# A change to a kernel

A Trainium2 kernel in Tile. Each change is traced through the code before it is run; then its result is given, and at the end why.

## The inputs

From the reference program:

~~~python
kernel_name = 'mk_gnn_ffn_d4_gnn_r32_0f6aa9'
~~~

The reference program's inputs, by name, type and shape:

~~~text
x: float32 [3125, 256]
src: int32 [53125]
dst: int32 [53125]
edge_attr_64: float32 [53125, 64]
edge_type_8: int32 [53125]
L0_gnn_g0: float32 [256]
L0_gnn_b0: float32 [256]
L0_gnn_W1a: float32 [256, 256]
L0_gnn_b1a: float32 [256]
L0_gnn_g1: float32 [256]
L0_gnn_bt1: float32 [256]
L0_gnn_W1b: float32 [256, 256]
L0_gnn_b1b: float32 [256]
L0_gnn_W2a: float32 [256, 256]
L0_gnn_b2a: float32 [256]
L0_gnn_g2: float32 [256]
L0_gnn_bt2: float32 [256]
L0_gnn_W2b: float32 [256, 256]
L0_gnn_b2b: float32 [256]
L0_ffn_W_fx: float32 [256, 512]
L0_ffn_b_fx: float32 [512]
L0_ffn_W_x: float32 [256, 512]
L0_ffn_b_x: float32 [512]
L0_ffn_W_slice: float32 [64, 64]
L0_ffn_b_slice: float32 [64]
L0_ffn_W_q: float32 [64, 64]
L0_ffn_W_k: float32 [64, 64]
L0_ffn_W_v: float32 [64, 64]
L0_ffn_W_out: float32 [512, 256]
L0_ffn_b_out: float32 [256]
L0_ffn_temperature: float32 [1, 8, 1, 1]
L1_gnn_W: float32 [256, 256]
L1_gnn_att_src: float32 [4, 64]
L1_gnn_att_dst: float32 [4, 64]
L1_gnn_bias: float32 [256]
L1_gnn_lin_w: float32 [256, 256]
L1_gnn_lin_b: float32 [256]
L1_ffn_Wr: float32 [256, 8]
L1_ffn_br: float32 [8]
L1_ffn_ln_g: float32 [8, 256]
L1_ffn_ln_b: float32 [8, 256]
L1_ffn_W1: float32 [8, 256, 1024]
L1_ffn_b1: float32 [8, 1024]
L1_ffn_W2: float32 [8, 1024, 256]
L1_ffn_b2: float32 [8, 256]
L2_gnn_W1: float32 [256, 576]
L2_gnn_b1: float32 [256]
L2_gnn_W2: float32 [256, 256]
L2_gnn_b2: float32 [256]
L2_gnn_W_ih: float32 [768, 256]
L2_gnn_b_ih: float32 [768]
L2_gnn_W_hh: float32 [768, 256]
L2_gnn_b_hh: float32 [768]
L2_ffn_router_w: float32 [32, 256]
L2_ffn_router_b: float32 [32]
L2_ffn_W1: float32 [32, 256, 64]
L2_ffn_b1: float32 [32, 64]
L2_ffn_W2: float32 [32, 64, 256]
L2_ffn_b2: float32 [32, 256]
L3_gnn_basis: float32 [4, 256, 256]
L3_gnn_w_comp: float32 [8, 4]
L3_gnn_bias: float32 [256]
L3_ffn_router_w1: float32 [256, 128]
L3_ffn_router_b1: float32 [128]
L3_ffn_router_w2: float32 [128, 6]
L3_ffn_router_b2: float32 [6]
L3_ffn_expert_w1: float32 [6, 256, 256]
L3_ffn_expert_b1: float32 [6, 256]
L3_ffn_expert_w2: float32 [6, 256, 256]
L3_ffn_expert_b2: float32 [6, 256]
L3_ffn_expert_w3: float32 [6, 256, 256]
L3_ffn_expert_b3: float32 [6, 256]
~~~

## The kernel

This version passes the check below. Parts that the changes do not touch are left out, as marked.

~~~python
from contextlib import ExitStack
import concourse.bass as bass
import concourse.tile as tile
from concourse import mybir
from concourse.masks import make_identity
from concourse._compat import with_exitstack
F32 = mybir.dt.float32
F32R = mybir.dt.float32r
BF16 = mybir.dt.bfloat16
FP16 = mybir.dt.float16
I32 = mybir.dt.int32
U32 = mybir.dt.uint32
AF = mybir.ActivationFunctionType
ALU = mybir.AluOpType
AX = mybir.AxisListType
PSUM = bass.MemoryType.PSUM
DRAM = bass.MemoryType.DRAM
N = 3125
E = 53125
D = 256
P = 128
NT = 25
NP = NT * P
# ... lines 24 to 27 left out
ET = 416
EP = ET * P
# ... lines 30 to 36 stand in the diff
@with_exitstack
def graph_kernel(ctx: ExitStack, tc: tile.TileContext, a: dict, out: bass.AP):
    nc = tc.nc
    def pool_of(**kw):
        return tc.tile_pool(reuse_waits="tile", **kw)
    const = ctx.enter_context(pool_of(name="const", bufs=1))
# ... lines 43 to 53 left out
    def phase(run, nw, nv=1):
        with pool_of(name="wpool", bufs=nw) as held["w"], pool_of(name="vpool", bufs=nv) as held["v"]:
# ... lines 56 to 87 left out
    def scatter(tab, idx, src, add=True):
# ... lines 89 to 93 left out
    X = const.tile([P, NT, D], F32, name="X", tag="X")
    def load_x():
        nc.sync.dma_start(X, a["x"].rearrange("(t p) f -> p t f", p=P))
    ident = const.tile([P, P], F32, name="ident", tag="ident")
    make_identity(nc, ident)
    before = const.tile([P, P], F32, name="before", tag="before")
# ... lines 100 to 106 left out
    gids = const.tile([P, 64], F32, name="gids", tag="gids")
    nc.gpsimd.iota(gids, pattern=[[1, 64]], base=0, channel_multiplier=0,
                   allow_small_or_imprecise_dtypes=True)
# ... lines 110 to 115 left out
    ones = const.tile([P, P], F32, name="ones", tag="ones")
# ... lines 117 to 119 left out
    ident_b = const.tile([P, P], BF16, name="ident_b", tag="ident_b")
# ... lines 121 to 130 left out
    nc.gpsimd.iota(lane_f, pattern=[[1, P]], base=0, channel_multiplier=0, allow_small_or_imprecise_dtypes=True)
    number = const.tile([P, NT], F32, name="number", tag="number")
    nc.gpsimd.iota(number, pattern=[[P, NT]], base=1, channel_multiplier=1, allow_small_or_imprecise_dtypes=True)
# ... lines 134 to 136 left out
    nc.gpsimd.iota(trash, pattern=[[0, 1]], base=TRASH, channel_multiplier=1,
                   allow_small_or_imprecise_dtypes=True)
    lane_b = const.tile([P, P], BF16, name="lane_b", tag="lane_b")
    nc.gpsimd.iota(lane_b, pattern=[[1, P]], base=0, channel_multiplier=0, allow_small_or_imprecise_dtypes=True)
    iota = const.tile([P, 64], F32, name="iota", tag="iota")
    nc.gpsimd.iota(iota, pattern=[[1, 64]], base=0, channel_multiplier=0,
                   allow_small_or_imprecise_dtypes=True)
    def clear(tab, rows=None):
        w = tab.shape[1]
        if rows is not None:
            nc.sync.dma_start(tab[rows[0]:rows[1], :], zero[:, :w])
# ... lines 148 to 154 stand in the diff
        mv = sm.tile([P, NT, 2], F32, name="mv", tag=f"{tag}mv")
        for j in range(n):
            nc.vector.bn_stats(st[:, j, :], src[:, j, :])
# ... lines 158 to 165 left out
    def turn(dst, src, n, psum, tag="pT"):
# ... lines 167 to 187 left out
        row = pool.tile([P, CH * P], F32, name="row", tag="row")
        r = rowf[s]
        nc.sync.dma_start(row, bass.AP(tensor=r.tensor, offset=r.offset + c * CH * P,
                                       ap=[[0, P], [1, CH * P]]))
# ... lines 192 to 206 left out
        with pool_of(name="edge", bufs=2) as pool, pool_of(name="epsum", bufs=4, space=PSUM) as psum:
# ... lines 208 to 212 left out
                    ps = psum.tile([P, width], F32, name="ps", tag="ps")
# ... lines 214 to 226 left out
    def split(hi, lo, src, cast=None):
# ... lines 228 to 231 left out
    def put_rows(tab, idx, src, rows, add=False):
# ... lines 233 to 241 left out
    def prefix(work, v, n, name):
        s = 1
        while s < n:
            o = work.tile(list(v.shape), F32, name=name, tag=f"{name}{s % 3}")
            nc.vector.tensor_tensor(o[:, s:, :], v[:, s:, :], v[:, :n - s, :], ALU.add)
            nc.vector.tensor_copy(o[:, :s, :], v[:, :s, :])
# ... lines 248 to 270 stand in the diff
        nc.vector.tensor_tensor(out.rearrange("p n (l k) -> p n l k", k=2),
                                lane[:, :k].rearrange("p (l k) -> p l k", k=2)[:, None].to_broadcast(pair),
                                e2.unsqueeze(2).to_broadcast(pair), ALU.is_equal)
    def running(work, oh, K):
        o4 = oh.rearrange("p (b t) k -> p b t k", b=4)
        n = ECT // 4
        run = work.tile([P, 4, n, K], oh.dtype, name="run", tag="run")
# ... lines 278 to 289 left out
        half = work.tile([P, ECT, h], oh.dtype, name="half", tag="half")
# ... lines 291 to 294 left out
    def sort_edges(work, psum, state):
        key2, total, row, base, beyond, sel = (state[k] for k in ("key2", "total", "row", "base", "beyond", "sel"))
        K = 2 * NT
        def chunk(c):
            cs = slice(c * ECT, (c + 1) * ECT)
            js = slice(AT[c], AT[c] + SPAN)
            oh = work.tile([P, ECT, K], BF16, name="oh", tag="oh")
            lanes(oh, key2[:, cs, :], ECT)
            run, part = running(work, oh, K)
            g = [work.tile([P, SPAN, NT], BF16, name=f"g{k}", tag=f"g{k}") for k in range(2)]
            grid = [P, SPAN, NT]
            for k in range(2):
# ... lines 307 to 313 stand in the diff
            nc.scalar.copy(pf.rearrange("p j i -> p (j i)"), ps[:, :SPAN * NT])
            nc.vector.tensor_tensor(total[:, js, :], total[:, js, :], g[0], ALU.add)
            before_ = work.tile([P, 2, NT], F32, name="before", tag="before")
# ... lines 317 to 331 left out
            nc.vector.tensor_tensor(row[:, cs], r, o[:, 0, :], ALU.add)
        return chunk
# ... lines 334 to 340 stand in the diff
            nc.sync.dma_start(si[:, k, :].rearrange("p (c t) -> p c t", c=EC),
                              a[f"{s}_run"][0:EP].rearrange("(c p t) -> p c t", c=EC, p=P))
        eti = work.tile([P, ET], I32, name="eti", tag="eti")
        nc.sync.dma_start(eti.rearrange("p (c t) -> p c t", c=EC),
                          a["etype_run"].rearrange("(c p t) -> p c t", c=EC, p=P))
        at = work.tile([P, 2, EC], F32, name="at", tag="at")
        for c in range(EC):
            nc.vector.memset(at[:, 0, c:c + 1], float(AT[c]))
            nc.vector.memset(at[:, 1, c:c + 1], float(FROM[c]))
        total = keep.tile([P, NT, NT], BF16, name="total", tag="total")
# ... lines 351 to 358 stand in the diff
            return v.rearrange("p (c t) -> p c t", c=EC)
        first = by_chunk(dt)[:, :, 0]
# ... lines 361 to 368 left out
        et = state["et"]
        nc.vector.tensor_copy(et, eti)
        row = state["row"]
        sel = keep.tile([P, EC, 2, SPAN], BF16, name="sel", tag="sel")
# ... lines 373 to 380 left out
        base = state["base"]
        beyond = state["beyond"]
        bad = work.tile([P, ET], F32, name="bad", tag="bad")
        nc.vector.tensor_single_scalar(bad, rel, 1.0, op=ALU.is_gt)
        nc.vector.scalar_tensor_tensor(bad, rel, 0.0, bad, op0=ALU.is_lt, op1=ALU.max)
        nc.vector.tensor_tensor(by_chunk(rel), by_chunk(dt), at[:, 0, :].unsqueeze(2).to_broadcast([P, EC, ECT]), ALU.subtract)
# ... lines 387 to 392 stand in the diff
        nc.vector.tensor_scalar(beyond, st, -1.0, float(NT - P * NS_ - FAR), op0=ALU.mult, op1=ALU.add)
        nc.vector.tensor_tensor(beyond, beyond, bad, ALU.mult)
        nc.vector.tensor_scalar(beyond, beyond, float(FAR), None, op0=ALU.add)
        def rest():
            nx = work.tile([P, ET], I32, name="nx", tag="si")
            nc.sync.dma_start(by_chunk(nx), a["dst_run"][1:EP + 1].rearrange("(c p t) -> p c t", c=EC, p=P))
            w = work.tile([P, ET], F32, name="w", tag="bad")
            nc.vector.tensor_single_scalar(nx, nx, 7, op=ALU.arith_shift_right)
            nc.vector.tensor_copy(w, nx)
            nc.vector.tensor_tensor(w, dt, w, ALU.is_gt)
            nc.vector.tensor_reduce(doubt[:, 3:4], w, AX.X, ALU.max)
            lob = work.tile([P, ET], BF16, name="lob", tag="hi")
            nc.vector.tensor_copy(lob, lo[:, 1, :])
            nc.sync.dma_start(drow[0, 0:EP].rearrange("(c p t) -> p c t", c=EC, p=P), by_chunk(lob))
            tail = work.tile([P, WT], F32, name="tail", tag="tail")
            nc.vector.memset(tail, 0.0)
# ... lines 409 to 434 stand in the diff
        nc.sync.dma_start(rec[:, :, 4:RE], a["attr_run"].rearrange("(c p t) f -> c p t f", c=EC, p=P)[c, :, t:t + EH])
        return rec
    def send_edges(rec, c, state):
        for t in range(c * ECT, (c + 1) * ECT):
            s = put_rows(etab, state["row"][:, t:t + 1], rec[:, t, :], NS_ * P)
            tc.declare_no_dep(s.ins, group="edges", reason="distinct rows")
            tc.declare_no_dep(s.ins, group="ends", reason="rows of other targets")
# ... lines 442 to 448 stand in the diff
    def turn_split(dst, src, n, psum, tag="pT"):
# ... lines 450 to 456 left out
    def split_weight(pool, work, src, name):
        n = src.shape[1]
        raw = work.tile([P, KC, n], F32, name="raw", tag=f"raw{n}")
        nc.sync.dma_start(raw, src.rearrange("(c p) n -> p c n", p=P))
        w = halves(pool, [P, KC, n], name)
        split(*w, raw)
        return w
    def split_row(pool, work, src, name):
        n = src.shape[1]
        raw = work.tile([2, n], F32, name="rawr", tag=f"rawr{n}")
        nc.sync.dma_start(raw, bass.AP(tensor=src.tensor, offset=src.offset, ap=[[0, 2], [1, n]]))
# ... lines 468 to 474 left out
    def batch_scale(st, g, b, n=1):
# ... lines 476 to 494 left out
        st = pool.tile([P, KC, 7, 6], F32, name="x0s", tag="x0s")
# ... lines 496 to 522 left out
    def count_block(work, psum, g, i, A):
        t, n = GRP[g]
        pa = psum.tile([P, 512], F32, name="pa", tag="pa")
        v = ends.rearrange("p (j i) k d -> p j i k d", i=SL)
        o = work.tile([P, 2, 5, P], BF16, name="oab", tag="oab")
        own = t <= i < t + n
        for k in range(2):
            lanes(o[:, k, :n, :], v[:, t:t + n, i, k, :], n)
            if own:
                lanes(o[:, k, n:n + 1, :], v[:, i, NT:SL, k, :], 1)
        for j in range(n):
            pairs = [(o[:, 0, j, :], o[:, 1, j, :])]
            if i == t + j:
                pairs += [(ident_b, ident_b), (o[:, 0, n, :], o[:, 1, n, :])]
# ... lines 537 to 542 stand in the diff
        for i in range(NT):
            A = block(i)
            for m in range(KC):
                for k in range(2):
                    mm = nc.tensor.matmul(pz[m][:, :n * P], lhsT=u[k][:, i, m * P:(m + 1) * P], rhs=A,
                                          start=(i == 0 and k == 0), stop=(i == NT - 1 and k == 1))
        for m in range(KC):
            nc.scalar.activation(zT[:, m, t * P:(t + n) * P], pz[m][:, :n * P], AF.Identity, bias=bias[:, m:m + 1])
            node_stats(st, m, g, zT)
        return mm
    def gin_hidden(pool, work, zT, st, gam, bet):
# ... lines 554 to 556 left out
        def group(t, n):
            ns = slice(t * P, (t + n) * P)
            for m in range(KC):
                nc.scalar.activation(zT[:, m, ns], zT[:, m, ns], AF.Relu, bias=sc[:, m, 1:2], scale=sc[:, m, 0:1])
            hs = halves(work, [P, KC, 512], "hz")
# ... lines 562 to 634 stand in the diff
                hidden = gin_hidden(pool, work, zT, st, v["g1"], v["bt1"])
                for t, n in GRP:
# ... lines 637 to 647 left out
            with pool_of(name="gn", bufs=1) as npool, \
# ... lines 649 to 671 stand in the diff
                with tc.issue_after(five[1].ins):
                    window_targets()
                hidden = gin_hidden(npool, work, zT, st, v["g2"], v["bt2"])
                for t, n in GRP:
                    hs = hidden(t, n)
                    for j in range(n):
                        js = slice(j * P, (j + 1) * P)
# ... lines 679 to 682 left out
    NQ, QT = 2 * NT, 10
    qtab = table("by_source", NQ * QT * P, RE)
    def empty_sources(z):
        for k in range(25):
            nc.sync.dma_start(qtab.rearrange("(p k b r) w -> p k b (r w)", p=P, k=25, r=QT)[:, k],
                              z[:, None, :].to_broadcast([P, 2, QT * RE]))
    def source_ends(s2, work):
        si = work.tile([P, 2, ET], I32, name="si2", tag="si")
        for k, s in enumerate(("src", "dst")):
            nc.sync.dma_start(si[:, k, :].rearrange("p (c t) -> p c t", c=EC),
                              a[f"{s}_run"][0:EP].rearrange("(c p t) -> p c t", c=EC, p=P))
        hi = work.tile([P, ET], I32, name="hi2", tag="hi")
        half = work.tile([P, ET], F32, name="half2", tag="bad")
        nc.vector.tensor_single_scalar(hi, si[:, 0, :], 6, op=ALU.arith_shift_right)
        nc.vector.tensor_copy(half, hi)
        nc.vector.tensor_copy(s2["key2"], half.unsqueeze(2).to_broadcast([P, ET, 2]))
        nc.vector.tensor_scalar(s2["base"], half, float(QT * P), None, op0=ALU.mult)
        nc.vector.tensor_single_scalar(hi, si[:, 0, :], 63, op=ALU.bitwise_and)
        nc.vector.tensor_copy(s2["beyond"], hi)
        nc.vector.tensor_copy(s2["et"], si[:, 1, :])
    def sort_sources(s2, pool):
        K = NQ
        total = pool.tile([P, K], F32, name="total2", tag="total2", bufs=1)
        nc.vector.memset(total, 0.0)
        def chunk(c, work, psum):
            cs = slice(c * ECT, (c + 1) * ECT)
            oh = work.tile([P, ECT, K], FP16, name="oh", tag="oh")
            lanes(oh, s2["key2"][:, cs, :], ECT)
# ... lines 711 to 717 stand in the diff
            nc.vector.tensor_tensor(run, run, part[:, 0:4, :].unsqueeze(2).to_broadcast([P, 4, ECT // 4, K]), ALU.add)
            rk = pick_sum(work, run, oh, K)
            o = work.tile([P, 2, ECT], F32, name="off", tag="off")
            nc.vector.tensor_scalar(o[:, 0, :], rk, float(QT * P), float(FAR), op0=ALU.is_ge, op1=ALU.mult)
            nc.vector.tensor_tensor(o[:, 1, :], rk, s2["base"][:, cs], ALU.add)
            nc.vector.tensor_tensor(s2["row"][:, cs], o[:, 0, :], o[:, 1, :], ALU.add)
            if c == EC - 1:
                w = work.tile([P, ET], F32, name="w2", tag="bad")
                nc.vector.tensor_copy(w, s2["row"])
# ... lines 727 to 729 left out
    def send_sources(pool, s2):
        n = 4 * EC
        recs = [record(pool, h) for h in range(2)]
        done = iter(range(n))
        def send():
            for _ in range(4):
                h = next(done)
                if h + 2 < n:
                    recs.append(record(pool, h + 2))
                hs = slice(h * EH, (h + 1) * EH)
                rec = recs[h]
                nc.gpsimd.memset(rec[:, :, 2:4], 0.0)
                nc.gpsimd.tensor_copy(rec[:, :, 0:1], s2["beyond"][:, hs].unsqueeze(2))
                nc.gpsimd.tensor_copy(rec[:, :, 1:2], s2["et"][:, hs].unsqueeze(2))
                for t in range(EH):
                    apart(put_rows(qtab, s2["row"][:, h * EH + t:h * EH + t + 1], rec[:, t, :], NQ * QT * P), id(qtab))
        return send
# ... lines 747 to 750 left out
        with pool_of(name="msg", bufs=1) as keep, pool_of(name="mw", bufs=1) as wp:
# ... lines 752 to 788 left out
                raw = wp.tile([64, D], F32, name="raw", tag="raw")
# ... lines 790 to 805 left out
                    rec = work.tile([P, QT, RE + 64], F32, name="rec", tag="rec", bufs=3)
                    nc.sync.dma_start(rec[:, :, 0:RE], qtab[h * QT * P:(h + 1) * QT * P, :].rearrange("(t p) w -> p t w", p=P))
                    g = work.tile([P, QT, D], F32, name="g", tag="g", bufs=3)
                    to = work.tile([P, QT], I32, name="to", tag="to", bufs=3)
# ... lines 810 to 816 left out
                    lo = work.tile([64, QT, P], F32R, name="lo", tag="lo")
# ... lines 818 to 824 left out
                    pa = psum.tile([64, 512], F32, name="pa", tag="pa")
                    for q in range(0, QT, 2):
                        ps = psum.tile([P, 2, D], F32, name="ps", tag="ps")
# ... lines 828 to 872 left out
        for src, places in ((be, ([(rows, 0), (rows, 2)], [(rows, 1)])), (bi, ([(rows, 3)], [(rows, 4)])),
                            (bh, ([(tail, 0)], [(tail, 1)]))):
# ... lines 875 to 917 left out
    GH = D + 8
# ... lines 919 to 926 stand in the diff
                nc.scalar.copy(r[:n, :], pt[:n, :])
                nc.sync.dma_start(erow[k, s * P:(s + n) * P].rearrange("(s r) -> s r", r=P), r[:n, :])
                yield
# ... lines 930 to 934 left out
    def window_start(j):
        return nc.values_load(starts[0:1, j:j + 1], engines=(mybir.EngineType.SP,), min_val=0, max_val=EP,
                              skip_runtime_bounds_check_because="clamped when computed")
    def window_load(out, src, r):
        nc.sync.dma_start(out, src[bass.ds(r, WT * P)].rearrange("(t p) -> p t", p=P))
    def window_targets():
        with pool_of(name="wto", bufs=1) as pool:
            to = pool.tile([P, NT, WT], I32, name="to", tag="to")
            for j in range(NT):
                window_load(to[:, j, :], a["dst_run"], window_start(j))
            at = pool.tile([P, NT, WT], F32, name="at", tag="at")
# ... lines 946 to 962 left out
        nc.vector.scalar_tensor_tensor(out, v, 0.2, v if w is None else w, op0=ALU.mult, op1=ALU.max)
    def gat_fast():
        gtab = table("gat_rows", NP, 260)
        with pool_of(name="gat", bufs=1) as pool:
            H = halves(pool, [P, NT, 260], "gh")
            A = pool.tile([P, NT, 16], F32R, name="ga", tag="ga")
            p0 = pool.tile([P, NT, 4], F32, name="p0", tag="p0")
            lane_p = pool.tile([P, 1], F32, name="lane_p", tag="lane_p")
# ... lines 971 to 977 stand in the diff
            gbias = pool.tile([P, KC], F32, name="gbias", tag="gbias")
# ... lines 979 to 1033 left out
            with pool_of(name="ge", bufs=2) as work, pool_of(name="gep", bufs=2, space=PSUM) as psum, \
# ... lines 1035 to 1043 left out
                    oD = work.tile([P, 10, P], F32, name="oD", tag="oD")
# ... lines 1045 to 1064 left out
                def by_blocks(pa, j):
                    for s0, n in GS:
# ... lines 1067 to 1072 left out
                        oD, e = target_parts(rows[1], ends[:, s:s + n, 1, :], j, n)
                        for q in range(0, n, 2):
                            ps = psum.tile([P, 2, 512], F32, name="ps", tag="ps")
# ... lines 1076 to 1078 left out
                            weighted_rows(m, ps[:, :, 0:D], ps[:, :, D:260], e[:, q:q + 2, :], 2)
                            for r in range(2):
                                nc.tensor.matmul(pa[:, :260], lhsT=oD[:, q + r, :], rhs=m[:, r, :],
# ... lines 1082 to 1088 stand in the diff
                        g = work.tile([P, 10, 260], F32, name="g", tag="g", bufs=4)
                        for t in range(n):
                            gather(g[:, t, :], gtab, idx[:, j, t0 + t:t0 + t + 1])
                        oD, e = target_parts(rows, wat[:, j, t0:t0 + n, :], j, n)
# ... lines 1093 to 1099 stand in the diff
                    hT = work.tile([P, KC, P], F32, name="hT", tag="hT")
                    for c in range(KC):
                        nc.tensor.transpose(pt[:, c, :], h[:, c * P:(c + 1) * P], ident)
# ... lines 1103 to 1107 left out
                def target(j):
                    pa = psum.tile([P, 512], F32, name="pa", tag="pa")
                    yield from (by_window if j in start else by_blocks)(pa, j)
                    if before_:
                        linear(*before_.pop())
                    h = work.tile([P, D], F32, name="h", tag="h", bufs=3)
                    nc.vector.tensor_tensor(h, H[0][:, j, 0:D].bitcast(F32), H[1][:, j, 0:D].bitcast(F32), ALU.add)
                    h3 = h.rearrange("p (h c) -> p h c", c=64)
                    nc.vector.tensor_tensor(h3, h3, p0[:, j, :].unsqueeze(2).to_broadcast([P, 4, 64]), ALU.mult)
                    nc.vector.tensor_tensor(h, pa[:, 0:D], h, ALU.add)
                    den = work.tile([P, 4], F32, name="den", tag="den")
                    nc.vector.tensor_tensor(den, pa[:, D:260], p0[:, j, :], ALU.add)
                    nc.vector.tensor_scalar(den, den, TINY, None, op0=ALU.add)
                    nc.vector.reciprocal(den, den)
                    nc.vector.tensor_tensor(h3, h3, den.unsqueeze(2).to_broadcast([P, 4, 64]), ALU.mult)
                    before_.append((j, h))
# ... lines 1124 to 1136 stand in the diff
    def tiles_of(j):
        return max(0, PER * j - SLACK), min(ET, PER * (j + 1) + SLACK)
    def edge_tiles(pool, work, psum):
        TQ = ET // 4
        raw = work.tile([TQ, 3, 4, P], I32, name="eraw", tag="eraw", bufs=1)
# ... lines 1142 to 1148 left out
        target = pool.tile([P, ET], F32, name="target", tag="target")
# ... lines 1150 to 1158 left out
        at = work.tile([P, ET], F32, name="eat", tag="eat", bufs=1)
        nc.vector.tensor_copy(at, ti)
        place = work.tile([P, ET], F32, name="eplace", tag="eplace", bufs=1)
        nc.gpsimd.iota(place, pattern=[[1, ET]], base=0, channel_multiplier=0, allow_small_or_imprecise_dtypes=True)
# ... lines 1163 to 1168 left out
        first = 6
        ttab = table("rel_t", 8 * NP, D)
        tview = ttab.rearrange("(q t p) f -> t p q f", q=8, p=P)
        with pool_of(name="rel", bufs=1) as pool:
# ... lines 1173 to 1179 left out
                raw = xp.tile([P, 8, D], F32, name="raw", tag="raw")
                nc.sync.dma_start(raw, a["L3_gnn_basis"].rearrange("(c p) n -> p c n", p=P))
                split(*bs, raw)
                wc = xp.tile([P, 4], F32, name="wc", tag="wc")
# ... lines 1184 to 1236 left out
                    oD = work.tile([P, PER + 2 * SLACK, P], F32R, name="oD", tag="oD", bufs=1)
                    lanes(oD[:, :n, :], place[:, :n, :], n)
                    pa = psum.tile([P, D], F32, name="pa", tag="pa")
# ... lines 1240 to 1246 left out
                    raw = work.tile([P, SL, 4], F32, name="raw", tag="raw")
# ... lines 1248 to 1253 left out
                    oS = work.tile([P, SL, P], FP16, name="oS", tag="oS")
# ... lines 1255 to 1262 left out
                        pc = psum.tile([P, 2, 512], F32, name="pc", tag="pc")
# ... lines 1264 to 1274 left out
                    pa = psum.tile([P, D], F32, name="pa", tag="pa")
# ... lines 1276 to 1298 left out
    def gin_general():
        W = Packed(weights("w_gin"))
        w1a, w1b = W.kmat(a["L0_gnn_W1a"]), W.kmat(a["L0_gnn_W1b"])
        w2a, w2b = W.kmat(a["L0_gnn_W2a"]), W.kmat(a["L0_gnn_W2b"])
        V = Packed(vectors("v_gin"))
        g0, b0 = V.spread(a["L0_gnn_g0"]), V.spread(a["L0_gnn_b0"])
        b1b, b2b = V.row(a["L0_gnn_b1b"]), V.row(a["L0_gnn_b2b"])
        b1a, g1, bt1 = (V.cols(a[f"L0_gnn_{k}"]) for k in ("b1a", "g1", "bt1"))
        b2a, g2, bt2 = (V.cols(a[f"L0_gnn_{k}"]) for k in ("b2a", "g2", "bt2"))
# ... lines 1308 to 1964 left out
    def moe_eight():
        E8, G, MG = 8, 256, 32
        ftab, dtab = table("e8_rows", NP, D), table("e8_out", NP, D)
        with pool_of(name="moe", bufs=1) as keep:
            with pool_of(name="moer", bufs=1, side="right") as pool, pool_of(name="moew", bufs=2, side="right") as work, \
                    pool_of(name="moep", bufs=2, space=PSUM) as psum:
                V = Packed(pool.tile([P, 512], F32, name="v", tag="v"))
# ... lines 1972 to 2041 left out
    def moe_thirty_two():
        E32, MG = 32, 56
        ftab, dtab = table("e32_rows", NP, D), table("e32_out", NP, D)
        with pool_of(name="top1", bufs=1) as keep:
            with pool_of(name="top1r", bufs=1, side="right") as pool, pool_of(name="top1w", bufs=2, side="right") as work, \
                    pool_of(name="top1p", bufs=2, space=PSUM) as psum:
                V = Packed(pool.tile([P, 512], F32, name="v", tag="v"))
# ... lines 2049 to 2093 left out
    def moe_six():
        E6, G, MG = 6, 256, 30
        ftab, dtab = table("e6_rows", NP, D), table("e6_out", NP, D)
        with pool_of(name="top2", bufs=1) as keep:
            with pool_of(name="top2r", bufs=1, side="right") as pool, pool_of(name="top2w", bufs=2, side="right") as work, \
                    pool_of(name="top2p", bufs=2, space=PSUM) as psum:
                V = Packed(pool.tile([P, 512], F32, name="v", tag="v"))
# ... lines 2101 to 2191 left out
            moe_six()
# ... lines 2193 to 2201 stand in the diff
    r = nc.values_load(flag, min_val=0, max_val=1, skip_runtime_bounds_check_because="0 or 1 as computed")
    with tc.If(r > 0):
        general()
def _laid_out(i):
    import numpy as np
    def row(v):
# ... lines 2208 to 2284 left out
~~~

## The check

Each version is built for the chip and then run in the instruction-level simulator with its race detector on. The run must end, and the outputs must be finite and agree with the reference within bounds. A version can fail by a data race, a semaphore race, a deadlock, NaN or inf, wrong values, a read of memory that it has not written, or a refusal by the build. The simulator fills memory that was never written with NaN and refuses most reads of bytes that still belong to an earlier tile. Tile gives a tile its slot at its first write; tiles of one tag take their slots in the order in which the code first writes them, while other ready work may be reordered; a deadlock over slots is found when the kernel is built.

## Change 1, to the kernel above

~~~diff
--- before.py
+++ after.py
@@ -30,7 +30,7 @@
 WT = 19
 CH = 16
 NCH = ET // CH
-GRP = [(0, 3), (3, 3), (6, 3), (9, 4), (13, 4), (17, 4), (21, 4)]
+GRP = [(0, 3), (3, 3), (6, 4), (10, 4), (14, 4), (18, 4), (22, 3)]
 KC = 2
 GW = 260
 LOW = -1.0e30
@@ -148,7 +148,7 @@
             return
         nc.sync.dma_start(tab.rearrange("(p b) w -> p b w", p=P),
                           zero[:, None, :w].to_broadcast([P, NR // P, w]))
-    doubt = const.tile([P, 7], F32, name="doubt", tag="doubt")
+    doubt = const.tile([P, 9], F32, name="doubt", tag="doubt")
     nc.vector.memset(doubt, 0.0)
     def ln_stats(src, n, tag="ln"):
         st = sm.tile([P, NT, 6], F32, name="st", tag=f"{tag}st")
@@ -248,23 +248,28 @@
             v, s = o, 2 * s
         return v
     SL = NT + 1
-    NS_ = NT * SL
+    BT = 18
+    NS_ = (BT + 2) * SL
     RE = 68
     EC, ECT = 8, ET // 8
+    BC = 6
     EH = ECT // 4
     FROM = [0, 2, 6, 9, 12, 15, 18, 21]
     SPAN = 5
     AT = [min(f, NT - SPAN) for f in FROM]
-    READY = [1, 1, 2, 4, 5, 6, 7]
+    READY = [1, 1, 3, 4, 5]
     etab = table("edges", P * NS_, 4)
     acnt = dram.tile([NT, P, NP], BF16, name="acnt", tag="acnt")
     erow = table("end_rows", 2, NS_ * P, BF16)
+    WL = 9
+    def window_tiles(j):
+        return WT if j < NT - 1 else WL
     EW = EP + WT * P
     drow = table("target_row", 1, EW, BF16)
     wat = const.tile([P, NT, WT, 2], BF16, name="wat", tag="wat")
     starts = const.tile([P, NT], I32, name="starts", tag="starts")
     TINY = 1e-16 * 1.4e-21
-    ends = const.tile([P, NS_, 2, 2], BF16, name="ends", tag="ends")
+    ends = const.tile([P, BT * SL, 2, 2], BF16, name="ends", tag="ends")
     def lanes(out, e2, n, lane=lane_b):
         k = out.shape[2]
         pair = [P, n, k // 2, 2]
@@ -307,7 +312,7 @@
                 nc.vector.tensor_tensor(g[k], sel[:, c, k, :].unsqueeze(2).to_broadcast(grid),
                                         part[:, 4, None, k * NT:(k + 1) * NT].to_broadcast(grid), ALU.mult)
             nc.vector.tensor_tensor(g[0], g[0], g[1], ALU.add)
-            ps = psum.tile([P, 512], F32, name="pfx", tag="pfx")
+            ps = psum.tile([P, 512], F32, name="pfx", tag="pa")
             chained(ps[:, :SPAN * NT], [(upper_b, g[0].rearrange("p j i -> p (j i)")),
                                         (ones_b, total[:, js, :].rearrange("p j i -> p (j i)"))])
             pf = work.tile([P, SPAN, NT], BF16, name="pf", tag="pf")
@@ -334,7 +339,7 @@
     def ends_by(pool):
         return {k: pool.tile(shape, dt, name=k, tag=k, bufs=n) for k, shape, dt, n in (
             ("key2", [P, ET, 2], BF16, 1), ("base", [P, ET], F32, 1), ("beyond", [P, ET], F32, 1), ("et", [P, ET], F32, 1),
-            ("row", [P, ET], I32, 2))}
+            ("row", [P, ET], I32, 1))}
     def edge_ends(keep, work, state):
         si = work.tile([P, 2, ET], I32, name="si", tag="si")
         for k, s in enumerate(("src", "dst")):
@@ -351,8 +356,8 @@
         nc.vector.memset(total, 0.0)
         hi = work.tile([P, 2, ET], I32, name="hi", tag="hi")
         nc.vector.tensor_single_scalar(hi, si, 7, op=ALU.arith_shift_right)
-        tl = keep.tile([P, 2, ET], F32, name="tl", tag="tl")
-        lo = keep.tile([P, 2, ET], F32, name="lo", tag="lo")
+        tl = work.tile([P, 2, ET], F32, name="tl", tag="tl")
+        lo = work.tile([P, 2, ET], F32, name="lo", tag="lo")
         nc.vector.tensor_copy(tl, hi)
         st, dt = tl[:, 0, :], tl[:, 1, :]
         def by_chunk(v):
@@ -387,6 +392,7 @@
         nc.vector.scalar_tensor_tensor(bad, rel, float(SPAN - 1), bad, op0=ALU.is_gt, op1=ALU.max)
         nc.vector.tensor_tensor(by_chunk(rel), by_chunk(dt), at[:, 1, :].unsqueeze(2).to_broadcast([P, EC, ECT]), ALU.subtract)
         nc.vector.scalar_tensor_tensor(bad, rel, 0.0, bad, op0=ALU.is_lt, op1=ALU.max)
+        nc.vector.tensor_reduce(doubt[:, 6:7], bad[:, BC * ECT:], AX.X, ALU.max)
         nc.vector.scalar_tensor_tensor(base, dt, float(SL), st, op0=ALU.mult, op1=ALU.add)
         nc.vector.scalar_tensor_tensor(base, bad, float(FAR), base, op0=ALU.mult, op1=ALU.add)
         nc.vector.tensor_tensor(bad, st, dt, ALU.is_equal)
@@ -409,26 +415,37 @@
             tb = work.tile([P, WT], BF16, name="tb", tag="tb")
             nc.vector.tensor_copy(tb, tail)
             nc.sync.dma_start(drow[0, EP:EW].rearrange("(p t) -> p t", p=P), tb)
-        def end():
-            w = work.tile([P, ET], F32, name="w", tag="bad")
-            nc.vector.tensor_copy(w, row)
-            nc.vector.tensor_reduce(doubt[:, 0:1], w, AX.X, ALU.max)
-            nc.vector.tensor_single_scalar(doubt[:, 0:1], doubt[:, 0:1], float(P * NS_), op=ALU.is_ge)
-        state.update(lo=lo, total=total, sel=sel)
-        return rest, end
-    def window_starts(work, psum, state):
-        w = work.tile([P, NT], F32, name="cw", tag="cw")
-        nc.vector.tensor_reduce(w, state["total"], AX.X, ALU.add)
-        ps = psum.tile([P, 512], F32, name="pfx", tag="pfx")
-        nc.tensor.matmul(ps[:, :NT], lhsT=ones, rhs=w, start=True, stop=True)
-        v = work.tile([P, NT, 1], F32, name="cv", tag="cv")
-        nc.vector.tensor_copy(v[:, :, 0], ps[:, :NT])
-        nc.vector.tensor_single_scalar(w, v[:, :, 0], float(WT * P), op=ALU.is_gt)
-        nc.vector.tensor_reduce(doubt[:, 4:5], w, AX.X, ALU.max)
-        run = prefix(work, v, NT, "csum")
-        nc.vector.tensor_tensor(w, run[:, :, 0], v[:, :, 0], ALU.subtract)
-        nc.vector.tensor_scalar(w, w, float(EP), None, op0=ALU.min)
-        nc.vector.tensor_copy(starts, w)
+        state.update(lo=lo, total=total, sel=sel, dt=by_chunk(dt))
+        return rest
+    def all_sent(work, row):
+        w = work.tile([P, BC * ECT], F32, name="w", tag="half")
+        nc.vector.tensor_copy(w, row[:, :BC * ECT])
+        nc.vector.tensor_reduce(doubt[:, 0:1], w, AX.X, ALU.max)
+        nc.vector.tensor_single_scalar(doubt[:, 0:1], doubt[:, 0:1], float(P * NS_), op=ALU.is_ge)
+    def window_starts(work, psum, dt):
+        grid = [P, EC, NT]
+        first = dt[:, :, 0]
+        later = work.tile([P, EC], F32, name="later", tag="later")
+        nc.vector.tensor_reduce(later, dt, AX.X, ALU.add)
+        nc.vector.scalar_tensor_tensor(later, first, -float(ECT), later, op0=ALU.mult, op1=ALU.add)
+        w, v = (work.tile(grid, F32, name=f"ws{k}", tag=f"ws{k}") for k in range(2))
+        f3 = first.unsqueeze(2).to_broadcast(grid)
+        nc.vector.scalar_tensor_tensor(w, f3, 1.0, gids[:, None, :NT].to_broadcast(grid), op0=ALU.add, op1=ALU.is_equal)
+        nc.vector.tensor_tensor(w, w, later.unsqueeze(2).to_broadcast(grid), ALU.mult)
+        nc.vector.tensor_tensor(v, f3, gids[:, None, :NT].to_broadcast(grid), ALU.is_lt)
+        nc.vector.scalar_tensor_tensor(w, v, float(ECT), w, op0=ALU.mult, op1=ALU.subtract)
+        c = work.tile([P, NT + 1], F32, name="wc", tag="wc")
+        nc.vector.tensor_reduce(c[:, :NT], w.rearrange("p c j -> p j c"), AX.X, ALU.add)
+        ps = psum.tile([P, 512], F32, name="pfx", tag="pa")
+        nc.tensor.matmul(ps[:, :NT], lhsT=ones, rhs=c[:, :NT], start=True, stop=True)
+        nc.vector.tensor_scalar(c[:, :NT], ps[:, :NT], 0.0, float(EP), op0=ALU.max, op1=ALU.min)
+        nc.vector.tensor_copy(starts, c[:, :NT])
+        nc.vector.memset(c[:, NT:], float(E))
+        n = work.tile([P, NT], F32, name="wn", tag="wn")
+        nc.vector.tensor_tensor(n, c[:, 1:], c[:, :NT], ALU.subtract)
+        nc.vector.tensor_single_scalar(n[:, NT - 1:], n[:, NT - 1:], float((WT - WL) * P), op=ALU.add)
+        nc.vector.tensor_single_scalar(n, n, float(WT * P), op=ALU.is_gt)
+        nc.vector.tensor_reduce(doubt[:, 4:5], n, AX.X, ALU.max)
     def record(pool, h):
         rec = pool.tile([P, EH, RE], F32, name="rec", tag="rec")
         c, t = h // 4, h % 4 * EH
@@ -442,7 +459,7 @@
             tc.add_to_no_dep_group("edges", s.ins)
     def load_ends(pool, g):
         t, n = GRP[g]
-        raw = pool.tile([P, 4 * SL, 4], F32, name="ends4", tag="ends4", bufs=2)
+        raw = pool.tile([P, 4 * SL, 4], F32, name="ends4", tag="ends4")
         i = nc.sync.dma_start(raw[:, :n * SL, :], etab.rearrange("(r s) w -> r s w", r=P)[:, t * SL:(t + n) * SL, :])
         tc.add_to_no_dep_group("ends", i.ins)
         nc.scalar.copy(ends[:, t * SL:(t + n) * SL, :, :], raw[:, :n * SL, 0:2].unsqueeze(3).to_broadcast([P, n * SL, 2, 2]))
@@ -537,6 +554,53 @@
             chained(pa[:, j * P:(j + 1) * P], pairs)
         for d in A:
             nc.scalar.copy(d, pa[:, :n * P])
+    HALF = 2048
+    def windows_of(pool, js):
+        n = len(js)
+        raw = pool.tile([P, 2, n, WT], I32, name="wraw", tag="wraw")
+        for k, j in enumerate(js):
+            r = window_start(j)
+            for i, v in enumerate(("dst", "src")):
+                window_load(raw[:, i, k, :], a[f"{v}_run"], r)
+        w = pool.tile([P, 3, n, WT], F32, name="wends", tag="wends")
+        to = pool.tile([P, n, WT, 2], BF16, name="wplace", tag="wplace")
+        def turned():
+            nc.vector.tensor_copy(w[:, 0:2], raw)
+            nc.vector.tensor_scalar(w[:, 2], w[:, 1], -float(HALF), None, op0=ALU.add)
+            for k, j in enumerate(js):
+                nc.vector.tensor_scalar(to[:, k], w[:, 0, k, :].unsqueeze(2).to_broadcast([P, WT, 2]), -float(P * j), None,
+                                        op0=ALU.add)
+        return w, to, turned
+    def count_windows(pool, work, psum, js, w, to, full):
+        lane = pool.tile([P, HALF], FP16, name="lane_w", tag="lane_w")
+        nc.gpsimd.iota(lane, pattern=[[1, HALF]], base=0, channel_multiplier=0, allow_small_or_imprecise_dtypes=True)
+        zb = pool.tile([P, 512], BF16, name="zb", tag="zb")
+        nc.gpsimd.memset(zb, 0.0)
+        for k, j in enumerate(js):
+            n = window_tiles(j)
+            oD = work.tile([P, WT, P], BF16, name="oDw", tag="oDw")
+            lanes(oD[:, :n, :], to[:, k, :n, :], n)
+            A = work.tile([P, NT, P], BF16, name="Aw", tag="Aw", bufs=1)
+            for turn_, (i0, i1) in enumerate(((0, HALF // P), (HALF // P, NT))):
+                banks = [(b, min(b + 4, i1)) for b in range(i0, i1, 4)]
+                pc = [psum.tile([P, 512], F32, name=f"pc{q}", tag=f"pc{q}") for q in range(len(banks))]
+                for q, (b0, b1) in enumerate(banks):
+                    nc.tensor.matmul(pc[q][:, :(b1 - b0) * P], lhsT=ident_b, rhs=zb[:, :(b1 - b0) * P], start=True, stop=False)
+                    if b0 <= j < b1:
+                        nc.tensor.matmul(pc[q][:, (j - b0) * P:(j - b0 + 1) * P], lhsT=ident_b, rhs=ident_b, start=False, stop=False)
+                for t in range(n):
+                    oS = work.tile([P, HALF], BF16, name="oSw", tag="oSw", bufs=3)
+                    nc.vector.tensor_scalar(oS[:, :(i1 - i0) * P], lane[:, :(i1 - i0) * P], w[:, 1 + turn_, k, t:t + 1], None,
+                                            op0=ALU.is_equal)
+                    for q, (b0, b1) in enumerate(banks):
+                        for i in range(b0, b1):
+                            nc.tensor.matmul(pc[q][:, (i - b0) * P:(i - b0 + 1) * P], lhsT=oS[:, (i - i0) * P:(i - i0 + 1) * P],
+                                             rhs=oD[:, t, :], start=False, stop=(t == n - 1 and i == b1 - 1))
+                    yield
+                for q, (b0, b1) in enumerate(banks):
+                    nc.scalar.activation(A[:, b0:b1, :].rearrange("p i d -> p (i d)"), pc[q][:, :(b1 - b0) * P], AF.Copy,
+                                         accum_out=full[:, k, 4 * turn_ + q:4 * turn_ + q + 1])
+            nc.scalar.dma_start(acnt[:, :, j * P:(j + 1) * P].rearrange("i p d -> p i d"), A)
     def aggregate(psum, g, u, block, zT, bias, st):
         t, n = GRP[g]
         pz = [psum.tile([P, 512], F32, name=f"pz{m}", tag=f"pz{m}") for m in range(KC)]
@@ -562,73 +626,100 @@
             split(hs[0][:, :, :n * P], hs[1][:, :, :n * P], zT[:, :, ns])
             return hs
         return group
+    PLAN = [(None, 4), (None, 4), (None, 4), (1, 0), (None, 4), (None, 4), (None, 4), (None, 4), (2, 0)] + 7 * [(None, 4)] + [(3, 8), (4, 8), (5, 0)]
+    ORDER = [0, 1, 2, 3, 5, 6, 4]
+    SOME = [1, 1, 1, 1, 1]
     def gin_fast(after):
         with pool_of(name="ginz", bufs=1) as zpool:
             zT = zpool.tile([P, KC, NP], F32, name="zT", tag="zT")
             st = zpool.tile([P, KC, 7, 6], F32, name="zst", tag="zst")
             u = halves(zpool, [P, NT, D], "u")
             five = {}
+            def stored(g, i, work, q, bufs):
+                t, n = GRP[g]
+                if i % 5 == 0:
+                    five[0] = work.tile([P, 5, 512], BF16, name="A5", tag="A5", bufs=bufs)
+                    five[1] = q.dma_start(five[0][:, :, :n * P], acnt[i:i + 5, :, t * P:(t + n) * P].rearrange("i p d -> p i d"))
+                A = work.tile([P, 512], F32R, name="A", tag="A", bufs=3)[:, :n * P]
+                nc.scalar.copy(A, five[0][:, i % 5, :n * P])
+                return A
             with pool_of(name="gk", bufs=1) as keep, pool_of(name="gsw", bufs=1) as swork, \
                     pool_of(name="gap1", bufs=1, space=PSUM) as psum1, \
-                    pool_of(name="gap", bufs=3, space=PSUM) as psum, \
+                    pool_of(name="gap", bufs=2, space=PSUM) as psum, \
                     tc.manual_schedule(engines={mybir.EngineType.DVE}):
                 z = keep.tile([P, QT * RE], F32, name="z", tag="z")
                 nc.gpsimd.memset(z, -1.0)
                 nc.sync.dma_start(etab.rearrange("(r s) w -> r (s w)", r=P).rearrange("r (k y) -> r k y", k=4),
                                   z[:, None, :NS_].to_broadcast([P, 4, NS_]))
-                spool = after.enter_context(pool_of(name="sorts", bufs=3, side="right"))
-                state = ends_by(spool)
-                rest, end = edge_ends(keep, swork, state)
-                rec = keep.tile([P, ET, 4], F32, name="rec4", tag="rec4")
+                state = ends_by(keep)
+                rec = keep.tile([P, BC * ECT, 4], F32, name="rec4", tag="rec4")
                 nc.gpsimd.memset(rec[:, :, 3:4], 0.0)
-                for k, w in enumerate((state["lo"][:, 0, :], state["lo"][:, 1, :], state["et"])):
-                    nc.scalar.copy(rec[:, :, k:k + 1], w.unsqueeze(2))
-                load_x()
                 v = gin_vectors(zpool)
-                sort = sort_edges(swork, psum1, state)
                 def chunk(c):
                     sort(c)
                     send_edges(rec, c, state)
-                    for g in range(7):
-                        if READY[g] == c:
+                    for g, r in enumerate(READY):
+                        if r == c:
                             load_ends(keep, g)
-                with pool_of(name="gi", bufs=1) as pool, pool_of(name="giw", bufs=1) as iwork:
+                with pool_of(name="gse", bufs=1) as ework:
+                    rest = edge_ends(keep, ework, state)
+                    sort = sort_edges(swork, psum, state)
+                    for k, w in enumerate((state["lo"][:, 0, :], state["lo"][:, 1, :], state["et"])):
+                        nc.scalar.copy(rec[:, :, k:k + 1], w[:, :BC * ECT].unsqueeze(2))
+                    load_x()
                     chunk(0)
-                    w1 = split_weight(pool, pool, a["L0_gnn_W1a"], "w1a")
-                    steps = gin_input(pool, iwork, psum, v, u, w1, zT)
-                    for c in range(1, 5):
-                        chunk(c)
-                        for _ in range((0, 5, 4, 9, 0)[c]):
-                            next(steps, None)
-                        if c == 1:
-                            empty_sources(z)
-                with pool_of(name="gw", bufs=2) as work:
-                    def counted(g, i):
-                        t, n = GRP[g]
-                        if i % 5 == 0:
-                            five[0] = work.tile([P, 5, 512], BF16, name="A5", tag="A5")
-                        A = work.tile([P, 512], F32R, name="A", tag="A", bufs=3)[:, :n * P]
-                        count_block(work, psum, g, i, (A, five[0][:, i % 5, :n * P]))
-                        if i % 5 == 4:
-                            nc.scalar.dma_start(acnt[i - 4:i + 1, :, t * P:(t + n) * P].rearrange("i p d -> p i d"),
-                                                five[0][:, :, :n * P])
-                        return A
-                    for g in range(7):
-                        aggregate(psum1, g, u, lambda i: counted(g, i), zT, v["b1a"], st)
-                        if g < 3:
-                            chunk(g + 5)
-                        if g == 0:
-                            rest()
-                        if g == 4:
-                            window_starts(swork, psum1, state)
-                            end()
-                            s2 = ends_by(spool)
-                            send = send_sources(spool, s2)
-                            source_ends(s2, swork)
-                            by_source = sort_sources(s2, spool)
-                        if g > 4:
-                            by_source(g - 5, swork, psum1)
-                            send()
+                    window_starts(ework, psum, state["dt"])
+                    rest()
+                by_windows = range(BT, NT)
+                full = keep.tile([P, NT - BT, 7], F32, name="full", tag="full")
+                nc.gpsimd.memset(full, 0.0)
+                with pool_of(name="gd", bufs=1) as dpool, pool_of(name="gdw", bufs=2) as dwork, \
+                        pool_of(name="gdp", bufs=1, space=PSUM) as dpsum:
+                    w, to, turned = windows_of(dpool, by_windows)
+                    counts = count_windows(dpool, dwork, dpsum, by_windows, w, to, full)
+                    def some(n):
+                        for _ in range(n):
+                            next(counts, None)
+                    with pool_of(name="gi", bufs=1) as pool, pool_of(name="giw", bufs=1) as iwork:
+                        w1 = split_weight(pool, pool, a["L0_gnn_W1a"], "w1a")
+                        steps = gin_input(pool, iwork, psum, v, u, w1, zT)
+                        next(steps)
+                        turned()
+                        for k, (c, m) in enumerate(PLAN):
+                            if c is not None:
+                                chunk(c)
+                            else:
+                                next(steps, None)
+                            some(m)
+                            if k == 8:
+                                empty_sources(z)
+                    with pool_of(name="gw", bufs=2) as work:
+                        def counted(g, i):
+                            t, n = GRP[g]
+                            if i % 5 == 0:
+                                five[0] = work.tile([P, 5, 512], BF16, name="A5", tag="A5")
+                            A = work.tile([P, 512], F32R, name="A", tag="A", bufs=3)[:, :n * P]
+                            count_block(work, psum, g, i, (A, five[0][:, i % 5, :n * P]))
+                            some(SOME[g])
+                            if i % 5 == 4:
+                                nc.scalar.dma_start(acnt[i - 4:i + 1, :, t * P:(t + n) * P].rearrange("i p d -> p i d"),
+                                                    five[0][:, :, :n * P])
+                            return A
+                        for g in ORDER:
+                            aggregate(psum1, g, u, lambda i: counted(g, i) if g < 5 else stored(g, i, work, nc.sync, 2),
+                                      zT, v["b1a"], st)
+                        some(1000)
+                    nc.vector.tensor_reduce(doubt[:, 7:8], full.rearrange("p k q -> p (k q)"), AX.X, ALU.max)
+                    nc.vector.tensor_single_scalar(doubt[:, 7:8], doubt[:, 7:8], 256.0, op=ALU.is_gt)
+                all_sent(swork, state["row"])
+                spool = after.enter_context(pool_of(name="sorts", bufs=3, side="right"))
+                s2 = ends_by(spool)
+                send = send_sources(spool, s2)
+                with pool_of(name="gse2", bufs=1) as ework:
+                    source_ends(s2, ework)
+                    by_source = sort_sources(s2, spool)
+                    by_source(0, ework, psum)
+                send()
             with pool_of(name="gm", bufs=1) as pool, pool_of(name="gmw", bufs=2) as work, \
                     pool_of(name="gmp", bufs=2, space=PSUM) as psum:
                 w1b, w2a = (split_weight(pool, pool, a[f"L0_gnn_W{k}"], f"w{k}") for k in ("1b", "2a"))
@@ -649,23 +740,13 @@
                     pool_of(name="g2w", bufs=2) as work, pool_of(name="g2p", bufs=2, space=PSUM) as psum, \
                     pool_of(name="s2w", bufs=1) as swork, pool_of(name="s2p", bufs=1, space=PSUM) as spsum, \
                     pool_of(name="erw", bufs=2) as ework:
-                def stored(g, i):
-                    t, n = GRP[g]
-                    if i % 5 == 0:
-                        five[0] = work.tile([P, 5, 512], BF16, name="A5", tag="A5", bufs=3)
-                        five[1] = nc.sync.dma_start(five[0][:, :, :n * P],
-                                                    acnt[i:i + 5, :, t * P:(t + n) * P].rearrange("i p d -> p i d"))
-                    A = work.tile([P, 512], F32R, name="A", tag="A", bufs=4)[:, :n * P]
-                    nc.scalar.copy(A, five[0][:, i % 5, :n * P])
-                    return A
                 w2b = split_weight(npool, npool, a["L0_gnn_W2b"], "w2b")
                 b2b = split_row(npool, npool, a["L0_gnn_b2b"], "b2b")
                 steps = end_rows(spsum, ework)
                 for g in range(7):
-                    if g + 2 < EC:
-                        by_source(g + 2, swork, spsum)
-                        send()
-                    last = aggregate(psum, g, u, lambda i: stored(g, i), zT, v["b2a"], st)
+                    by_source(g + 1, swork, spsum)
+                    send()
+                    last = aggregate(psum, g, u, lambda i: stored(g, i, work, nc.sync, 3), zT, v["b2a"], st)
                     with tc.issue_after(last.ins):
                         for _ in range(2):
                             next(steps, None)
@@ -711,7 +792,7 @@
             run, part = running(work, oh, K)
             cnt = work.tile([P, K], F32, name="cnt2", tag="cnt2")
             nc.vector.tensor_copy(cnt, part[:, 4, :])
-            ps = psum.tile([P, 512], F32, name="pfx2", tag="pfx")
+            ps = psum.tile([P, 512], F32, name="pfx2", tag="pa")
             chained(ps[:, :K], [(upper, cnt), (ones, total)])
             nc.vector.tensor_tensor(total, total, cnt, ALU.add)
             nc.vector.tensor_tensor(part[:, 0:4, :], part[:, 0:4, :], ps[:, None, :K].to_broadcast([P, 4, K]), ALU.add)
@@ -919,8 +1000,8 @@
     GS = [(0, 8), (8, 8), (16, 10)]
     def end_rows(psum, pool):
         for k in range(2):
-            for s in range(0, NS_, P):
-                n = min(P, NS_ - s)
+            for s in range(0, BT * SL, P):
+                n = min(P, BT * SL - s)
                 pt = psum.tile([P, P], BF16, name="per", tag="per")
                 nc.tensor.transpose(pt[:n, :], ends[:, s:s + n, k, 0], ident_b)
                 r = pool.tile([P, P], BF16, name="er", tag="er")
@@ -971,7 +1052,8 @@
             nc.gpsimd.iota(lane_p, pattern=[[0, 1]], base=0, channel_multiplier=1, allow_small_or_imprecise_dtypes=True)
             lane_n = pool.tile([P, 1], F32, name="lane_n", tag="lane_n")
             nc.vector.tensor_scalar(lane_n, lane_p, -1.0, None, op0=ALU.mult)
-            start = {j: window_start(j) for j in range(NT) if j % 3 != 1}
+            blocks = range(1, 17, 2)
+            start = {j: window_start(j) for j in range(NT) if j not in blocks}
             idx = pool.tile([P, NT, WT], I32, name="idx", tag="idx")
             for j in start:
                 window_load(idx[:, j, :], a["src_run"], start[j])
@@ -1082,7 +1164,7 @@
                                                  start=(s0 + q + r == 0), stop=(s0 + q + r == NT))
                         yield
                 def by_window(pa, j):
-                    for t0, n in ((0, 10), (10, 9)):
+                    for t0, n in ((0, 10), (10, 9)) if window_tiles(j) > 10 else ((0, window_tiles(j)),):
                         rows = work.tile([P, 10 * P], BF16, name="eall", tag="eall1", bufs=3)
                         nc.sync.dma_start(rows[:, :n * P],
                                           drow[0:1, bass.ds(start[j] + t0 * P, n * P)].to_broadcast([P, n * P]))
@@ -1093,7 +1175,7 @@
                         weighted_rows(g[:, :n, :], g[:, :n, 0:D], g[:, :n, D:260], e[:, :n, :], n)
                         for t in range(n):
                             nc.tensor.matmul(pa[:, :260], lhsT=oD[:, t, :], rhs=g[:, t, :],
-                                             start=(t0 + t == 0), stop=(t0 + t == WT - 1))
+                                             start=(t0 + t == 0), stop=(t0 + t == window_tiles(j) - 1))
                         yield
                 def linear(j, h):
                     pt = psum1.tile([P, KC, P], F32, name="pt", tag="pt")
@@ -1124,13 +1206,14 @@
                 def windows(js):
                     for j in js:
                         yield from target(j)
-                for j in range(1, NT, 3):
-                    pair = [windows([k for k in (j - 1, j + 1) if k < NT]), target(j)]
+                by_w = iter(start)
+                for j in blocks:
+                    pair = [windows([next(by_w), next(by_w)]), target(j)]
                     while pair:
                         for p in list(pair):
                             if next(p, pair) is pair:
                                 pair.remove(p)
-                for _ in target(NT - 1):
+                for _ in windows(by_w):
                     pass
                 linear(*before_.pop())
     PER, SLACK = E // N, 3
@@ -2193,9 +2276,9 @@
     fast()
     flag = const.tile([1, 1], I32, name="flag", tag="flag")
     with pool_of(name="flp", bufs=1, space=PSUM) as psum:
-        nc.vector.tensor_reduce(doubt[:, 6:7], doubt[:, 0:6], AX.X, ALU.max)
+        nc.vector.tensor_reduce(doubt[:, 8:9], doubt[:, 0:8], AX.X, ALU.max)
         pf = psum.tile([1, P], F32, name="pf", tag="pf")
-        nc.tensor.transpose(pf, doubt[:, 6:7], ident)
+        nc.tensor.transpose(pf, doubt[:, 8:9], ident)
         worst = sm.tile([1, 1], F32, name="worst", tag="worst")
         nc.vector.tensor_reduce(worst, pf, AX.X, ALU.max)
         nc.vector.tensor_copy(flag, worst)
~~~

### Trace

1. Hunks in order.
 - `GRP` is regrouped to (0,3),(3,3),(6,4),(10,4),(14,4),(18,4),(22,3).
 - `doubt` grows to 9 columns.
 - `BT`, `BC`, `WL`, `window_tiles` are new; `NS_` becomes 520, `ends` 468 slots, `READY` five entries.
 - PSUM tag `pfx` becomes `pa`; `row` gets one buffer; `tl`, `lo` move to `work`.
 - The check of `bad` in `doubt[:, 6:7]` is new; `end` becomes `all_sent`; `window_starts` is rewritten from `dt`.
 - `ends4` drops to one buffer.
 - `windows_of` and `count_windows` are new: tags `pc0`..`pc3`, `Aw`, `oSw`, `oDw`, and stores into `acnt`.
 - `PLAN`, `ORDER`, `SOME` are new and `gin_fast` is restructured; `stored` moves up and takes a queue.
 - The second pass calls `by_source(g + 1, ...)`; `end_rows` covers `BT * SL`.
 - GAT uses `blocks = range(1, 17, 2)`; the final flag reads columns 0:8 into 8:9.

2. Sort range. Do six chunks cover target tiles 0..17? `FROM[6]` is 18, and the line with `at[:, 1, :]` sets `bad` where `dt - FROM < 0`. `tensor_reduce(doubt[:, 6:7], bad[:, BC * ECT:]...)` therefore flags any target below 18 in chunks 6 and 7. Chunk 5 has AT 15 and SPAN 5, so it reaches tile 19, and `NS_ = (BT + 2) * SL` holds tiles 0..19. The row range fits.

3. `READY`. Groups 0 and 1 (tiles 0..5) load after chunk 1; chunk 2 starts at 6. Group 2 (6..9) loads after chunk 3; chunk 4 starts at 12. Group 3 (10..13) loads after chunk 4; chunk 5 starts at 15. Group 4 (14..17) loads after chunk 5, the last one sent. Each load comes after every chunk that can write its rows.

4. `window_starts`. For a run of 52 edges with first tile f and `later` edges in f+1, column j gets 52 where f < j, less `later` where j = f+1. That is the number of edges below tile j. A run spanning more than two tiles is marked by `rel > 1`, which reaches `doubt` through column 6 or through `all_sent`. For j = 24 the added (19 − 9)·128 turns the comparison with 2432 into E − c > 1152, which matches `WL`.

5. PSUM. `gap1` holds `pz0`, `pz1` (2 banks), `gap` holds `pa` with 2 buffers, and `gdp` holds `pc0`..`pc3` (4 banks): 8 in all, provided the unprinted `gin_input` uses only `pa`. The earlier form had three tags in `gap1` and three buffers per tag in `gap`, and two tags in `gap` would have needed 9 banks, so one tag fits.

6. Accumulation in `count_windows`. The first matmul covers every column the bank will use, with `rhs=zb` and `start=True`; the later ones have `start=False`. The Trainium skill's PSUM page says a first_mm matmul clears the bits of the whole bank in its quadrants and that later matmuls add where the bit is set. Only one start is issued per bank, so no partial sum is lost. Lanes 0..2047 are exact in FP16, and the second half compares with `w[:, 2]`, which is source − 2048. The halves have 16 and 9 tiles, giving 4 and 3 banks and 7 columns of `full`, cleared by `memset(full, 0.0)`.

7. Generators outside the count. `by_source` runs with 0 in the first pass and 1..7 in the second; `send` runs 8 times for 32 records. `end_rows` yields 4 × 2 = 8 times against 14 calls. `start` has 17 entries; eight pairs take 16 and `windows(by_w)` takes j = 24. These counts agree. The `gin_input` yield count is left out, so whether 15 `next(steps)` suffice is not shown.

8. Who writes `acnt`, and when? Groups 0..4 write their own columns in `counted`. Columns of tiles 18..24 are written only by `nc.scalar.dma_start(acnt[:, :, j * P:(j + 1) * P]...)` at the end of each window in `count_windows`. That generator advances only on `some`. A window with 19 tiles yields 2 × 19 = 38 times; window 24 yields 18. Windows 18..23 make 228 yields, the whole 246. The store of a window is emitted by the `next` after its last yield:
 - window 18: call 39
 - window 21: call 153
 - window 22: call 191
 - window 23: call 229
 - window 24: call 247

9. Calls before the readers. `PLAN` has 3 + 4 + 7 = 14 entries `(None, 4)`, which is 56, plus 8 + 8, giving 72. `ORDER` is `[0, 1, 2, 3, 5, 6, 4]`. Groups 0..3 run `counted` for i = 0..24, each with `some(SOME[g])`, and every `SOME` is 1: 4 × 25 = 100. The total at the start of group 5 is 172.

10. Group 5 is (18, 4). `stored` reads `acnt[i:i + 5, :, t * P:(t + n) * P]`, tiles 18..21. Call 153 emitted the store of window 21, and 172 exceeds it, so all four windows precede the read in the code and Tile orders the load after those stores. This reader is sound.

11. Group 6 is (22, 3), tiles 22..24. The lambda picks `stored` for g ≥ 5, and `stored` contains no `some`, so group 5 did not advance the count. It is still 172: inside window 22, whose store needs call 191. Group 6's five loads at i = 0, 5, 10, 15, 20 thus read columns 22·128..25·128 of `acnt` with no earlier write in the code.

12. Could something else write those columns before? `acnt` is one DRAM tile, and `counted` in groups 0..3 writes only tiles 0..13. The old form stored groups 5 and 6 through `counted`; that is gone. Could the later stores overtake the load? Windows 22..24 are emitted during group 4 (25 more calls, to 197) and by `some(1000)`, after the load in code order. Tile's access tracking makes those stores wait for the earlier read, so the order is fixed the wrong way round. `manual_schedule` names only DVE and does not supply the missing values.

13. Consequence. The load into `A5` takes never-written bytes, which the simulator holds as NaN. They would go through `nc.scalar.copy(A, ...)` into the matmuls of group 6, then `zT` and `node_stats`, and batch statistics would spread them to every node. The read itself comes first.

14. Rest, briefly. `all_sent` reads only `row[:, :BC * ECT]`, which chunks 0..5 wrote. `lob` reads `lo` inside the `gse` scope, so it is live. `by_blocks` takes j up to 15, below `BT`. SBUF space cannot be totalled from the printed lines.

15. Weighing. The decisive fault is the load of `acnt` for group 6 at count 172, when window 24's store needs call 247. It holds on every schedule, since dependencies follow code order. The build has no printed reason to refuse it, and no cycle arises because the stores only wait for the load. The forecast is a read of memory never written, with NaN downstream as the second reading of the same fault.

Verdict before the run: it reads memory that it has not written, or goes out of bounds (chance of passing: 4 in 100).

### Result

The version produced NaN or inf.

~~~text
NonfiniteError: acnt_112 has 245760 nan elements, 100%
~~~

## Trying a fix

Steps 8 to 12 hold: 245760 = 5 · 128 · 384, the first five-row load of group 6 (n = 3) at count 172. Group 5's would be 327680. `SOME` must supply 75 more calls before group 6 to reach 247.

~~~diff
--- before.py
+++ after.py
@@ -629,5 +629,5 @@
     PLAN = [(None, 4), (None, 4), (None, 4), (1, 0), (None, 4), (None, 4), (None, 4), (None, 4), (2, 0)] + 7 * [(None, 4)] + [(3, 8), (4, 8), (5, 0)]
     ORDER = [0, 1, 2, 3, 5, 6, 4]
-    SOME = [1, 1, 1, 1, 1]
+    SOME = [2, 2, 2, 2, 1]
     def gin_fast(after):
         with pool_of(name="ginz", bufs=1) as zpool:
~~~

Groups 0..3 now make up to 200 calls, so 72 + 200 = 272 exceeds 247 before group 5 starts. Every window store then precedes both readers in code order; surplus calls return None. No tile or bank is added. The remaining risk is a later fault, in the second pass or the GAT windows, that the NaN read hid, or a DVE order that blocks on a slot; both look small. Chance of passing: 88 in 100.

The patched version passed the check.

The run confirms that 200 calls in groups 0 to 3 put every window store before both readers; it was not run on a chip. The patch cures the fault. "`SOME` must supply" is too strong: draining `counts` just before group 6 would also do. The windows now end at call 247, inside group 3, so group 4 overlaps none of them. The balance rests on fixed counts: `PLAN` or `ORDER` could break it.

## Why change 1 failed

The rule that decides the case comes from code order and Tile's dependency tracking: a read coded first is not made to wait for a write coded later. Before the change, groups 5 and 6 of the first pass went through `counted`, and `stored` ran in the second pass, after every store.

A chip (not run) would sum whatever bytes the DRAM held, so it is harmed; no printed line that fills `doubt` checks this read.

The trace in hindsight. The fault and its place were forecast rightly; the verdict named a read of unwritten memory, and the run reported that read as NaN in `acnt_112`. Step 11 decided it, on the counts of steps 8 and 9, which hold when recounted. Step 13 foresaw NaN going on through `A`, but the run stopped at the read itself.

Steps 5, 7 and 14 left doubts over `gin_input` and SBUF space. Since a run reached this read, the build found room in SBUF and PSUM. The yield count of `gin_input` stays unprinted, though the patched version keeps the same `PLAN` and passed.

To carry over. When a change moves a producer into a generator advanced in small doses, count the advances made before each reader in code order, including readers that do not advance it, and compare with the call that emits the store.
